# A change to a kernel

A Trainium2 kernel in raw Bass. Each change is traced through the code before it is run; then its result is given, and at the end why.

## The inputs

The reference program's inputs, by name, type and shape:

~~~text
L0_attn_x: float32 [4, 1024, 128]
L0_attn_Wq: float32 [128, 128]
L0_attn_Wk: float32 [128, 128]
L0_attn_Wv: float32 [128, 128]
L0_attn_Wf1: float32 [128, 8]
L0_attn_Wf2: float32 [8, 128]
L0_attn_Wg: float32 [128, 16]
L0_attn_Wo1: float32 [128, 8]
L0_attn_Wo2: float32 [8, 128]
L0_attn_ln_w: float32 [128]
L0_attn_Wout: float32 [128, 128]
L0_ffn_w_router: float32 [16, 128]
L0_ffn_gate_up_proj: float32 [16, 128, 512]
L0_ffn_down_proj: float32 [16, 256, 128]
L0_ffn_w_gate: float32 [256, 128]
L0_ffn_w_up: float32 [256, 128]
L0_ffn_w_down: float32 [128, 256]
~~~

## The kernel

This version passes the check below. Parts that the changes do not touch are left out, as marked.

~~~python
import numpy as np
import concourse.bass as bass
from concourse import mybir
from contextlib import ExitStack
F32 = mybir.dt.float32
I32 = mybir.dt.int32
U32 = mybir.dt.uint32
ALU = mybir.AluOpType
ACT = mybir.ActivationFunctionType
AX = mybir.AxisListType
B, N, D = 4, 1024, 128
H = 16
HD = D // H
C = 32
P = 128
NOUT = (N + 2) // 3
L2 = -(-NOUT // C)
L1 = (N - C * L2) // C
T1 = C * L1
SKIP = (N - NOUT) - T1
NT = L1 + L2
ROWS = 3 * L2
LN_EPS = 1e-5
NORM_EPS = 1e-12
E, F = 16, 256
COLS = P * HD
HALF = COLS // 2
assert T1 + C * L2 == N and SKIP >= 0
U = 2
class Tokens:
    def __init__(self, name, rows, valid):
        self.name, self.rows = name, rows
        self.n = len(rows)
        self.need = (valid - E) // P + E
        self.tiles = -(-self.need // U) * U
        self.groups = [(4 * g, min(4 * g + 4, self.n)) for g in range(-(-self.n // 4))]
class Run:
    def __init__(self, t, first, n, g0, base):
        self.t, self.first, self.n, self.g0, self.base = t, first, n, g0, base
OTHERS = Tokens("others", [j for j in range(ROWS) if j % 3], 2 * B * (N // 3))
MIXED = Tokens("mixed", [j for j in range(ROWS) if j % 3 == 0], B * NOUT)
def row_valid():
    tok = 3 * L2 * (np.arange(P)[:, None] % C) - 3 * SKIP + np.arange(ROWS)[None, :]
    return (tok >= 0) & (tok < N)
def constants():
# ... lines 46 to 62 left out
    parts["prefer"] = np.tile(E - np.arange(E)[None, :], (P, 1))
    parts["steps128"] = np.tile(P * np.arange(OTHERS.n)[None, :], (P, 1))
    parts["tileno"] = np.tile(np.arange(OTHERS.tiles)[None, :], (P, 1))
# ... lines 66 to 70 left out
CONST, AT = constants()
FF, Y, K, PP, VV = range(5)
GROUPS = [(4 * g, min(4 * g + 4, NT)) for g in range(-(-NT // 4))]
QGROUPS = [(4 * g, min(4 * g + 4, L2)) for g in range(-(-L2 // 4))]
NG, NQ = len(GROUPS), len(QGROUPS)
def spread(ap, *shape):
    return ap.to_broadcast([P, *shape])
def build(nc, a, out, xs, ys, scr):
    ctx = ExitStack()
    with ctx:
        def sb(name, shape, dt=F32):
            return ctx.enter_context(nc.sbuf_tensor(name, shape, dt))
        def sem(name):
            return ctx.enter_context(nc.semaphore(name))
        V, S, G, T = nc.vector, nc.scalar, nc.gpsimd, nc.tensor
# ... lines 86 to 117 left out
        lnw = sb("lnw", [P, 1])
        state = sb("state", [P, 2, HALF])
        grown = sb("grown", [P, 3, 2, HALF])
        decayed, work = grown[:, 0], grown[:, 1:3].rearrange("p e h x -> p h e x")
        work_all = grown[:, 1:3].rearrange("p e h x -> p (e h x)")
        uv = sb("uv", [P, 2, 2, HALF])
        ucopy, vterm = uv[:, 0], uv[:, 1]
        mv = sb("mv", [P, NT + L2, 2])
# ... lines 126 to 132 left out
        ps = [ctx.enter_context(nc.psum_tensor(f"ps{i}", [P, 2, HALF], F32)) for i in range(4)]
        bank = [ps[i // 2][:, i % 2, :] for i in range(8)]
        s_cst, s_x, s_xf, s_wa = sem("s_const"), sem("s_x"), sem("s_xf"), sem("s_attn_weights")
        s_zero, s_xfz = sem("s_zeros"), sem("s_xf_zeroed")
        s_st, s_mv, s_sd, s_rs, s_xn = sem("s_stats"), sem("s_mv"), sem("s_std"), sem("s_rstd"), sem("s_xn")
        s_tp, s_xT = sem("s_transposed"), sem("s_xT")
        s_wt, s_wtc, s_wp, s_w = sem("s_wlow_transposed"), sem("s_wlowT"), sem("s_wproduct"), sem("s_wfo")
        s_wge = sem("s_wge")
        s_pj, s_ev, s_sq = sem("s_projected"), sem("s_evicted"), sem("s_ksq")
        s_ss, s_no, s_nm, s_rk, s_rb = sem("s_ss"), sem("s_norm"), sem("s_normmax"), sem("s_rk"), sem("s_rb")
        s_rke = sem("s_rk_spread")
        s_k, s_fk, s_fkk, s_gk = sem("s_k"), sem("s_fk"), sem("s_fkk"), sem("s_gk")
        s_c, s_gc, s_y, s_m, s_p = sem("s_c"), sem("s_gc"), sem("s_y"), sem("s_m"), sem("s_p")
        two = lambda n: [sem(f"{n}{h}") for h in (0, 1)]
        s_state, s_prod, s_red, s_term = two("s_state"), two("s_prod"), two("s_red"), two("s_term")
        s_add, s_dec, s_uc, s_bp, s_ba = two("s_add"), two("s_dec"), two("s_uc"), two("s_bp"), two("s_ba")
        s_usum, s_uterm = two("s_usum"), two("s_uterm")
        s_open, s_bs, s_bc = sem("s_open"), sem("s_bsum"), sem("s_bcopy")
        s_min, s_bin = sem("s_matrices_in"), sem("s_sums_in")
        s_mout, s_bout, s_sout = sem("s_m_out"), sem("s_b_out"), sem("s_s_out")
        s_cm, s_cb, s_ca = sem("s_chain_mul"), sem("s_chain_sums"), sem("s_chain_state")
        s_chout = sem("s_chain_out")
        s_vd, s_q = two("s_vd"), two("s_q")
        s_o, s_og, s_mu, s_od, s_osq, s_dw = (sem("s_o"), sem("s_og"), sem("s_mu"), sem("s_od"), sem("s_osq"),
                                              sem("s_dw"))
        s_var, s_sd2, s_rs2, s_at, s_x1 = sem("s_var"), sem("s_std2"), sem("s_rstd2"), sem("s_at"), sem("s_x1")
        gu = steps[:].rearrange("p a b c -> p (a b c)")[:, 0:E * 2 * F]
        dw = steps[:].rearrange("p a b c -> p (a b c)")[:, E * 2 * F:E * 3 * F]
        wnat = sb("wnat", [P, 7, D])
        wT = sb("wT", [P, 6, P])
        wrT = sb("wrT", [P, E])
        uv_all = uv[:].rearrange("p a b c -> p (a b c)")
        rooms = [early[:, L2 * P:]]
        def take(n, dt=F32):
            k = next(k for k, r in enumerate(rooms) if r.shape[1] >= n)
            piece, rooms[k] = rooms[k][:, 0:n], rooms[k][:, n:]
            return piece if dt == F32 else piece.bitcast(dt)
        fb = {}
        w16, rest = work_all.shape[1] // D, OTHERS.n - work_all.shape[1] // D
# ... lines 172 to 208 left out
        def xT_route(t, g):
            lo, hi = t.groups[g]
            return gateT[:, 0:(hi - lo) * P] if t is OTHERS else work_all[:, lo * P:hi * P]
        def xT_shared(t, g):
            lo, hi = t.groups[g]
            return work_all[:, 0:(hi - lo) * P] if t is OTHERS else work_all[:, lo * P:hi * P]
        at = {OTHERS.name: 4 * P, MIXED.name: MIXED.n * P}
        f_silu = {t.name: work_all[:, at[t.name]:at[t.name] + 4 * P] for t in (OTHERS, MIXED)}
        f_h = {OTHERS.name: work_all[:, 8 * P:16 * P].rearrange("p (k x) -> p k x", k=2),
               MIXED.name: uv_all[:, 0:8 * P].rearrange("p (k x) -> p k x", k=2)}
        left = steps[:].rearrange("p a b c -> p (a b c)")[:, E * 3 * F:L1 * 5 * P]
        assert 4 * U * P <= left.shape[1]
        e_in, e_xT = (left[:, k * 2 * U * P:(k + 1) * 2 * U * P].rearrange("p (b u d) -> p b u d", b=2, u=U)
                      for k in (0, 1))
        e_y = sb("e_y", [P, 2, U, P])
        e_sg = rk[:].rearrange("p (u d) -> p u d", u=U)
        e_h, e_hT = sb("e_h", [P, U, F]), sb("e_hT", [P, U, F])
        b_x, b_h = bank[6][:, 0:U * P], bank[7]
        def b_gu(run, b):
            return (bank[0], bank[1]) if b and run is not RUNS[1] else (bank[4], bank[5])
        def b_y(run):
            return bank[6][:, U * P:] if run is RUNS[1] else bank[2][:, 0:U * P]
        b_gate, b_up, b_tok = (bank[0], bank[2]), (bank[1], bank[3]), bank[7]
        def b_xT(t, g):
            return bank[6] if t is OTHERS else (bank[6], bank[3], bank[0])[g]
        b_rank = {OTHERS.name: (bank[4], bank[5]), MIXED.name: (bank[4], bank[5])}
        s_wf, s_wft, s_wfT = sem("s_ffn_weights"), sem("s_ffn_w_transposed"), sem("s_ffn_wT")
        s_we = sem("s_expert_weights")
        s_xz = sem("s_slots_zeroed")
        s_fst, s_fmv, s_fsd, s_frs, s_fn = (sem("s_f_stats"), sem("s_f_mv"), sem("s_f_std"), sem("s_f_rstd"),
                                            sem("s_f_normed"))
        s_lt, s_lx, s_lg, s_flc = sem("s_r_transposed"), sem("s_r_xT"), sem("s_logits"), sem("s_logits_out")
        s_late, s_shift = sem("s_rows_again"), sem("s_shift")
# ... lines 242 to 252 left out
        SETS = (OTHERS, MIXED)
        GB = {OTHERS.name: 0, MIXED.name: len(OTHERS.groups)}
        TB = {OTHERS.name: 0, MIXED.name: OTHERS.n}
        GA = {OTHERS.name: 0, MIXED.name: len(OTHERS.groups)}
        PARTS = ((0, MIXED.n // 2 + 1), (MIXED.n // 2 + 1, MIXED.n))
        both = OTHERS.tiles // U
        BESIDE = 12
        RUNS = [Run(OTHERS, 0, BESIDE, 0, (0, 0)),
# ... lines 261 to 264 left out
        for lo, hi in GROUPS:
            jobs += [(wqkv[:, 1], lo, hi, K, ACT.Silu), (wqkv[:, 2], lo, hi, VV, ACT.Silu)]
        for lo, hi in QGROUPS:
            jobs.append((wqkv[:, 0], L1 + lo, L1 + hi, None, ACT.Silu))
        for lo, hi in GROUPS:
            jobs += [(wfo[:, 0], lo, hi, FF, ACT.Sigmoid), (wge[:], lo, hi, Y, ACT.Sigmoid)]
        for lo, hi in QGROUPS:
            jobs.append((wfo[:, 1], lo, hi, None, ACT.Sigmoid))
        NJ = len(jobs)
        BEGIN, SHARED_EVERY, PAIRS_FROM, PAIR_EVERY = 3, 5, 33, 3
        NSILU = 2 * NG + NQ
        NOG = len(OTHERS.groups)
        RK_FIRST = 2
        rks, fk_at, fkk_at, gk_at = (early[:, k * 2 * HALF:(k + 1) * 2 * HALF].rearrange("p (b x) -> p b x", b=2)
                                     for k in range(4))
        def at_group(ap, g):
            lo, hi = GROUPS[g]
            return ap[:, g % 2, 0:(hi - lo) * P].rearrange("p (s x) -> p s x", x=P)
        NTP = NG + NQ
        def slot(lo, hi, k):
            return steps[:, lo:hi, k, :]
        def cols(ap, lo, hi):
            return ap[:, lo * P:hi * P].rearrange("p (s x) -> p s x", x=P)
        def psum(b, lo, hi):
            return bank[b][:, 0:(hi - lo) * P].rearrange("p (s x) -> p s x", x=P)
        def rows_of(ap, t, lo, hi):
            if t is MIXED:
                return ap[:, 3 * lo:3 * hi - 2:3, :]
            return ap[:, 3 * lo // 2:3 * hi // 2, :].rearrange("p (r q) d -> p r q d", q=3)[:, :, 1:3, :]
        def tiles_of(ap, t):
            if t is MIXED:
                return ap.rearrange("p (r d) -> p r d", d=D)
            return ap.rearrange("p (r q d) -> p r q d", q=2, d=D)
        def over_pairs(engine, run, pair):
            n = run.n
            looped = (n - 3) // 2 * 2
            with engine.Fori(0, looped // 2) as half:
                i = half * 2
                for k in (0, 1):
                    pair(i, k, 3)
            for k in range(looped, n):
                pair(0, k, n - 1 - k)
        REGION = ((0, L1), (L1, L2))
        def per_col(tile, k, n, h, w):
            x = slice(h * P // 2, (h + 1) * P // 2) if w == HD else slice(0, P)
            ap = steps[:, bass.ds(tile, 1), k:k + n, x].rearrange("p t e x -> p (t e) x")
            return ap.unsqueeze(3).to_broadcast([P, n, P * 4 // w, w])
        def wide(ap, w):
            return ap.rearrange("p (e x w) -> p e x w", e=1, w=w)
        def routed(t):
            return (xs[t.name].rearrange("(m p) d -> p m d", p=P), ys[t.name].rearrange("(m p) d -> p m d", p=P))
        def middle_rows(b):
            n = 3 * SKIP
            return out[b, ROWS - n:(C - 1) * ROWS - n:3, :].rearrange("(g r) d -> g r d", r=L2)
        def pairs_in_out(engine, run):
            x_in, y_out = routed(run.t)
            def load(i, k):
                if type(i) is not int or i + k >= 2:
                    engine.wait_ge(s_et, i + (k + run.g0 - 1))
                elif run.g0:
                    engine.wait_ge(s_et, run.g0)
                engine.dma_start(e_in[:, k % 2], x_in[:, bass.ds(i * U + (k + run.first) * U, U), :]
                             ).then_inc(s_ei[k % 2], 16)
            def pair(i, k, ahead):
                if ahead > 2:
                    load(i, k + 3)
                engine.wait_ge(s_eo, i + (k + run.g0 + 2))
                engine.dma_start(y_out[:, bass.ds(i * U + (k + run.first) * U, U), :], e_y[:, k % 2]
                             ).then_inc(s_ew[k % 2], 16)
# ... lines 334 to 337 left out
        def _(sp):
# ... lines 339 to 345 left out
            for b in range(B):
# ... lines 347 to 351 left out
                last = N - ((C - 1) * ROWS - n)
                sp.dma_start(xf[g0 + C - 1:g0 + C, 0:last, :], a["x"][b:b + 1, N - last:, :]).then_inc(s_xf, 16)
            sp.wait_ge(s_zero, 2)
            sp.wait_ge(s_xn, NT + L2)
            for t in SETS:
                sp.dma_start(xs[t.name].rearrange("(m p) d -> p m d", p=P),
                             zeros[:, 0:D].unsqueeze(1).to_broadcast([P, t.tiles + 1, D])).then_inc(s_xz, 16)
                sp.dma_start(ys[t.name][t.tiles * P:, :], zeros[:, 0:D]).then_inc(s_xz, 16)
            for r in (0, 1):
                if r:
                    for h in (0, 1):
                        sp.wait_ge(s_state[h], L1 + 1)
                        sp.wait_ge(s_bp[h], L1 + 1)
                    sp.dma_start(gu.rearrange("p (e f) -> p e f", e=E), a["gate_up_proj"].rearrange("e p f -> p e f")
# ... lines 366 to 370 left out
                for h in (0, 1):
                    sp.wait_ge(s_state[h], sum(n + 1 for _, n in REGION[:r + 1]))
                sp.dma_start(scr["m"][r].rearrange("(b p) x -> p b x", p=P),
                             state[:].rearrange("p a (b x) -> p (a b) x", b=B // 2)).then_inc(s_mout, 16)
# ... lines 375 to 396 left out
            def load_one(i):
                sp.wait_ge(s_et, i + run.g0)
                sp.dma_start(e_in[:, 0], x_in[:, bass.ds((i + run.first) * U, U), :]).then_inc(s_ei[0], 16)
            def store_one(i):
                sp.wait_ge(s_eo, i + (run.g0 + 2))
                sp.dma_start(y_out[:, bass.ds((i + run.first) * U, U), :], e_y[:, 0]).then_inc(s_ew[0], 16)
# ... lines 403 to 414 left out
            for b in range(B):
                g0 = b * C
                sp.dma_start(out[b:b + 1, 1:ROWS - n, :], xf[g0:g0 + 1, n + 1:, :]).then_inc(s_out, 16)
                for q in (1, 2):
                    sp.dma_start(out[b, ROWS - n + q:(C - 1) * ROWS - n:3, :].rearrange("(g r) d -> g r d", r=L2),
                                 xf[g0 + 1:g0 + C - 1, q::3, :]).then_inc(s_out, 16)
                    sp.dma_start(out[b:b + 1, N - last + q:N:3, :],
                                 xf[g0 + C - 1:g0 + C, q:last:3, :]).then_inc(s_out, 16)
            for part, (lo, hi) in enumerate(PARTS):
                sp.wait_ge(s_fin, 2 + part)
# ... lines 425 to 430 left out
        def _(act):
# ... lines 432 to 442 left out
            act.wait_ge(s_wt, 1)
            S.activation(wlowT[:], bank[7][0:HD, 0:2 * P].rearrange("p (a b) -> p a b", a=2), ACT.Copy).then_inc(s_wtc, 1)
            act.wait_ge(s_wp, 1)
            S.activation(wfo[:], bank[7][:, 0:2 * D].rearrange("p (a b) -> p a b", a=2), ACT.Copy).then_inc(s_w, 1)
            act.wait_ge(s_wft, 1)
            S.activation(wT[:, 0:4], bank[6].rearrange("p (k x) -> p k x", k=4), ACT.Copy).then_inc(s_wfT, 1)
            S.activation(wT[:, 4:6], bank[7][:, 0:2 * P].rearrange("p (k x) -> p k x", k=2), ACT.Copy).then_inc(s_wfT, 1)
            S.activation(wrT[:], bank[7][:, 2 * P:2 * P + E], ACT.Copy).then_inc(s_wfT, 1)
            act.wait_ge(s_mv, NT)
            act.wait_ge(s_zero, 2)
# ... lines 453 to 455 left out
            def copy_xT(n):
                lo, hi = (GROUPS + QGROUPS)[n]
                act.wait_ge(s_tp, n + 1)
                S.activation(cols(xnT if n < NG else xaT, lo, hi), psum(n % 2, lo, hi), ACT.Copy).then_inc(s_xT, 1)
            def route_xT(t, g):
                lo, hi = t.groups[g]
                act.wait_ge(s_lt, GB[t.name] + g + 1)
                S.activation(xT_route(t, g), b_xT(t, g)[:, 0:(hi - lo) * P], ACT.Copy).then_inc(s_lx, 1)
            def logits_out(t):
                act.wait_ge(s_lg, 1 + (t is MIXED))
                S.activation(fb[t.name]["lg"], b_tok[:, 0:t.n * E], ACT.Copy).then_inc(s_flc, 1)
            def score(t):
                act.wait_ge(s_mx, 1 + (t is MIXED))
                S.activation(fb[t.name]["score"], fb[t.name]["mx"], ACT.Sigmoid).then_inc(s_score, 1)
            def row_std(t):
                q = fb[t.name]
                act.wait_ge(s_fmv, TB[t.name] + t.n)
                S.activation(q["rstd"][:], q["mv"][:, :, 1], ACT.Sqrt, bias=eps[:]).then_inc(s_fsd, 1)
            def norm_rows(t, dst, lo, hi, done):
                q = fb[t.name]
                for j in range(lo, hi):
                    S.activation(dst[j], xf[:, t.rows[j]], ACT.Identity, bias=q["shift"][:, j:j + 1],
                                 scale=q["rstd"][:, j:j + 1]).then_inc(done, 1)
            def evict(j):
                _, lo, hi, k, func = jobs[j]
                act.wait_ge(s_pj, j + 1)
                if k is None:
                    dst = cols(qT, lo - L1, hi - L1) if func == ACT.Silu else cols(gateT, lo, hi)
                else:
                    dst = slot(lo, hi, k)
                S.activation(dst, psum(2 + j % 4, lo, hi), func).then_inc(s_ev, 1)
                if k == K:
                    act.wait_ge(s_ev, j + 1)
                    S.activation(slot(lo, hi, PP), slot(lo, hi, K), ACT.Square).then_inc(s_sq, 1)
# ... lines 490 to 499 left out
            def spread_rk(g):
                lo, hi = GROUPS[g]
                act.wait_ge(s_rk, 1 + (g >= RK_FIRST))
                if g >= 2:
                    act.wait_ge(s_rb, g - 1)
                S.activation(at_group(rks, g).rearrange("p s (h i) -> p (s h) i", i=HD),
                             rk[:, lo * H:hi * H].unsqueeze(2).to_broadcast([P, (hi - lo) * H, HD]),
                             ACT.Copy).then_inc(s_rke, 1)
            for g in range(NG):
                evict(NSILU + 2 * g)
# ... lines 510 to 521 left out
            def shared(t):
                for g, (lo, hi) in enumerate(t.groups):
                    n, w = GA[t.name] + g, (hi - lo) * P
                    if t is OTHERS:
                        act.wait_ge(s_ft, n + 1)
                        S.activation(xT_shared(t, g), b_xT(t, g)[:, 0:w], ACT.Copy).then_inc(s_fx, 1)
                    for k in (0, 1):
                        act.wait_ge(s_fgu, 2 * n + k + 1)
                        if n or k:
                            act.wait_ge(s_fh, 2 * n + k)
                        S.activation(f_silu[t.name][:, 0:w], b_gate[k][:, 0:w], ACT.Silu).then_inc(s_fsg, 1)
            act.sem_inc(s_uc[0], 1)
            act.sem_inc(s_uc[1], 1)
            for r, (_, n) in enumerate(REGION):
                base = r * L1
                with act.Fori(0, n) as i:
                    for h in (1, 0):
                        act.wait_ge(s_uterm[h], i + (base + 1))
                        act.wait_ge(s_bp[h], i + (base + 1))
                        S.activation(ucopy[:, h], bank[2 * h + 1], ACT.Copy).then_inc(s_uc[h], 1)
                for h in (0, 1):
                    act.wait_ge(s_bp[h], base + n + 1)
                act.wait_ge(s_bs, 2 * r + 2)
                S.activation(ucopy, ps[2][:], ACT.Copy).then_inc(s_bc, 1)
                if r == 0:
                    logits_out(OTHERS)
                    norm_rows(OTHERS, late, 0, OTHERS.n, s_late)
                    score(OTHERS)
                    act.wait_ge(s_bout, 16)
            act.wait_ge(s_bout, 32)
            def copy_x(run, i, k, b):
                act.wait_ge(s_et, i + (k + run.g0 + 1))
                S.activation(e_xT[:, b], b_x.rearrange("p (u d) -> p u d", u=U), ACT.Copy).then_inc(s_ex, 1)
            def silu(run, i, k, u, b):
                act.wait_ge(s_eg, i * U + ((k + run.g0) * U + u + 1))
                if type(i) is not int or i + k + run.g0:
                    act.wait_ge(s_eh, i * U + ((k + run.g0 - 1) * U + u + 1))
                S.activation(e_sg[:, u], b_gu(run, b)[u][:, 0:F], ACT.Silu).then_inc(s_es, 1)
            def copy_h(run, i, k):
                act.wait_ge(s_eht, i + (k + run.g0 + 1))
                S.activation(e_hT[:], b_h.rearrange("p (u x) -> p u x", u=U), ACT.Copy).then_inc(s_ehc, 1)
            def copy_y(run, i, k, b, written):
                act.wait_ge(s_ey, i + (k + run.g0 + 1))
                act.wait_ge(s_ew[b], written)
                S.activation(e_y[:, b], b_y(run).rearrange("p (u d) -> p u d", u=U), ACT.Copy).then_inc(s_eo, 1)
            def pairs(run):
                def pair(i, k, ahead):
                    if ahead:
                        silu(run, i, k + 1, 0, (k + 1) % 2)
                    copy_h(run, i, k)
                    if ahead:
                        silu(run, i, k + 1, 1, (k + 1) % 2)
                    if ahead > 1:
                        copy_x(run, i, k + 2, k % 2)
                    copy_y(run, i, k, k % 2, i * 8 + 16 * (k // 2 + 1 + run.base[k % 2]))
# ... lines 577 to 586 left out
            def v_term(i, h):
                act.wait_ge(s_red[h], i + NT)
                tile = i + L1
                if h and type(i) is not int:
                    act.reg_add(turn, turn, 1)
                    tile = act.snap(turn, min_val=L1, max_val=NT - 1)
                for v in range(4):
                    ins = S.activation(vterm[:, h].rearrange("p (x v) -> p x v", v=4)[:, :, v],
                                       steps[:, bass.ds(tile, 1), VV, :].rearrange("p a x -> p (a x)"),
                                       ACT.Copy, scale=c["diag8"][:, 4 * h + v:4 * h + v + 1])
                ins.then_inc(s_vd[h], 1)
            def step(i, begins, ends, more=True):
                if ends:
                    for u in range(U):
# ... lines 601 to 635 left out
            for j in range(MIXED.n):
                S.activation(q["scaled"][j], q["rows"][j], ACT.Copy, scale=q["score"][:, j:j + 1]).then_inc(s_sc, 1)
            shared(MIXED)
            pairs(RUNS[2])
# ... lines 640 to 642 left out
            for b in range(B):
                g0 = b * C
                act.dma_start(out[b:b + 1, 0:1, :], xf[g0:g0 + 1, n:n + 1, :]).then_inc(s_ends, 16)
                act.dma_start(out[b:b + 1, N - last:N:3, :], xf[g0 + C - 1:g0 + C, 0:last:3, :]).then_inc(s_ends, 16)
        def pool_tt(dst, src, tile, k, h, w):
            tile = G.snap(tile)
            return G.tensor_tensor(wide(dst, w), wide(src, w), per_col(tile, k, 1, h, w), ALU.mult)
        @block.gpsimd
        def _(pool):
# ... lines 652 to 655 left out
            G.tensor_copy(wge[:].rearrange("p (h i) -> p h i", i=HD),
                          wgs[:].unsqueeze(2).to_broadcast([P, H, HD])).then_inc(s_wge, 1)
            def scatter_tile(t, j):
                q = fb[t.name]
                pool.wait_ge(s_sc, TB[t.name] + j + 1)
                G.indirect_dma_start(xs[t.name], bass.IndirectOffsetOnAxis(ap=q["idx"][:, j:j + 1].bitcast(U32), axis=0),
                                     q["scaled"][j], None).then_inc(s_scat[t.name], 16)
            def scatter(t):
                pool.wait_ge(s_xz, 64)
                pool.wait_ge(s_idx, 1 + (t is MIXED))
                for j in range(t.n):
                    scatter_tile(t, j)
            def gather(t, pairs):
                q = fb[t.name]
                for k in (0, 1):
                    pool.wait_ge(s_ew[k], 16 * (pairs[k] + 1))
                for j in range(t.n):
                    G.indirect_dma_start(q["back"][:, j * D:(j + 1) * D], None, ys[t.name],
                                         bass.IndirectOffsetOnAxis(ap=q["idx"][:, j:j + 1].bitcast(U32), axis=0)
                                         ).then_inc(s_gat[t.name][int(t is MIXED and j >= PARTS[1][0])], 16)
            def last_p(g):
                lo, hi = GROUPS[g]
                pool.wait_ge(s_m, g + 1)
                G.tensor_tensor(slot(lo, hi, PP), slot(lo, hi, PP), slot(lo, hi, Y), ALU.add).then_inc(s_p, 1)
            for g, (lo, hi) in enumerate(GROUPS):
                pool.wait_ge(s_k, g + 1)
                pool.wait_ge(s_ev, NSILU + 2 * g + 2)
                if g >= 2:
                    pool.wait_ge(s_y, g - 1)
                G.tensor_tensor(at_group(fk_at, g), slot(lo, hi, FF), slot(lo, hi, K), ALU.mult).then_inc(s_fk, 1)
                pool.wait_ge(s_fk, g + 1)
                G.tensor_tensor(at_group(fkk_at, g), at_group(fk_at, g), slot(lo, hi, K), ALU.mult).then_inc(s_fkk, 1)
                if g >= 2:
                    last_p(g - 2)
            last_p(NG - 2)
            last_p(NG - 1)
            for h in (0, 1):
                pool.sem_inc(s_bp[h], 1)
            for r, (_, n) in enumerate(REGION):
                base = r * L1
                last = base + n - 1
                def v_times_u(h, tile, n):
                    pool.wait_ge(s_uc[h], n + 1)
                    pool.wait_ge(s_ba[h], n)
                    pool_tt(vterm[:, h], ucopy[:, h], tile, VV, h, HD).then_inc(s_bp[h], 1)
                def add_u_term(h, step):
                    pool.wait_ge(s_uterm[h], step)
                    G.tensor_tensor(decayed[:, h], decayed[:, h], work[:, h, 1], ALU.add).then_inc(s_add[h], 1)
                with pool.Fori(1, n) as i:
                    for h in (1, 0):
                        add_u_term(h, i + base)
                    for h in (1, 0):
                        v_times_u(h, (i * -1) + (last + 1), i + base)
                for h in (1, 0):
                    add_u_term(h, base + n)
                for h in (1, 0):
                    v_times_u(h, base, base + n)
            first = NT + 2
            pool.wait_ge(s_xz, 64)
            pool.wait_ge(s_idx, 1)
            for m in range(1, 2 * C):
                r, i = (m - 1) // C, (m - 1) % C
                pool.wait_ge(s_bin, 32 * (r + 1))
                if m > 2:
                    pool.wait_ge(s_ca, m - 2 + (m - 3) // C + 1)
                G.tensor_copy(ch_pr[:, m % 2, :, :, HD], ch_b[r][:, :, i, :]).then_inc(s_cb, 1)
                if m <= OTHERS.n:
# ... lines 723 to 736 left out
            with pool.Fori(0, L2) as i:
                tile = i + L1
                for h in (0, 1):
                    pool.wait_ge(s_state[h], i + (first + 1))
                    if h:
                        pool.reg_add(turn, turn, 1)
                        tile = pool.snap(turn, min_val=L1, max_val=NT - 1)
                    pool_tt(decayed[:, h], state[:, h], tile, FF, h, 4).then_inc(s_dec[h], 1)
                for h in (0, 1):
                    pool.wait_ge(s_state[h], i + (first + 2))
                    G.tensor_tensor(qs[:, bass.ds(i, 1), h].rearrange("p s x v -> p (s x) v"),
                                    state[:, h].rearrange("p (x v) -> p x v", v=4),
# ... lines 749 to 757 left out
        def _(dve):
            chained = [0]
            def link(ins):
                chained[0] += 1
                ins.then_inc(s_link, 1)
                dve.wait_ge(s_link, chained[0])
            def row_stats(t):
                q, t0 = fb[t.name], TB[t.name]
                if t is MIXED:
                    dve.wait_ge(s_x1, L2)
                for j, row in enumerate(t.rows):
                    V.bn_stats(q["stats"][:, j], xf[:, row]).then_inc(s_fst, 1)
                for j in range(t.n):
                    dve.wait_ge(s_fst, t0 + j + 1)
                    V.bn_aggr(q["mv"][:, j], q["stats"][:, j]).then_inc(s_fmv, 1)
            def row_norm(t):
                q, m = fb[t.name], t is MIXED
                dve.wait_ge(s_fsd, 1 + m)
                V.reciprocal(q["rstd"][:], q["rstd"][:]).then_inc(s_frs, 1)
                dve.wait_ge(s_frs, 1 + m)
                for j, row in enumerate(t.rows):
                    V.tensor_scalar(q["rows"][j], xf[:, row], q["mv"][:, j, 0:1], q["rstd"][:, j:j + 1], ALU.subtract,
                                    ALU.mult).then_inc(s_fn, 1)
            def route(t):
# ... lines 782 to 796 left out
                link(V.tensor_tensor(oh, prefer, q["mw"].unsqueeze(2).to_broadcast(full), ALU.is_equal))
                V.tensor_tensor(oh, oh, c["valid_" + t.name].unsqueeze(2).to_broadcast(full), ALU.mult).then_inc(s_oh, 1)
                V.memset(r_one, 1.0).then_inc(s_link, 1)
                V.memset(r_keep, 1.0).then_inc(s_link, 1)
# ... lines 801 to 829 left out
            def shared_h(t, g, k):
                lo, hi = t.groups[g]
                n, w = GA[t.name] + g, (hi - lo) * P
                dve.wait_ge(s_fsg, 2 * n + k + 1)
                if n and not k:
                    dve.wait_ge(s_fy, n)
                V.tensor_tensor(f_h[t.name][:, k, 0:w], f_silu[t.name][:, 0:w], b_up[k][:, 0:w], ALU.mult).then_inc(s_fh, 1)
            def shared_add(t, g):
                lo, hi = t.groups[g]
                dve.wait_ge(s_fy, GA[t.name] + g + 1)
                V.tensor_tensor(rows_of(xf, t, lo, hi), rows_of(xf, t, lo, hi), tiles_of(b_tok[:, 0:(hi - lo) * D], t),
                                ALU.add).then_inc(s_fa, 1)
            def gate(run, i, k, b):
                if type(i) is not int or i + k + run.g0:
                    dve.wait_ge(s_eht, i + (k + run.g0))
                for u in range(U):
                    dve.wait_ge(s_es, i * U + ((k + run.g0) * U + u + 1))
                    V.tensor_tensor(e_h[:, u], e_sg[:, u], b_gu(run, b)[u][:, F:], ALU.mult).then_inc(s_eh, 1)
# ... lines 848 to 884 left out
            def y_and_p(g):
                lo, hi = GROUPS[g]
                dve.wait_ge(s_c, g + 1)
                V.tensor_tensor(slot(lo, hi, PP), slot(lo, hi, Y), psum(1, lo, hi), ALU.mult).then_inc(s_gc, 1)
                V.tensor_tensor(at_group(gk_at, g), slot(lo, hi, Y), slot(lo, hi, K), ALU.mult).then_inc(s_gk, 1)
                dve.wait_ge(s_gk, g + 1)
                dve.wait_ge(s_gc, g + 1)
                V.scalar_tensor_tensor(slot(lo, hi, Y), at_group(fk_at, g), -1.0, slot(lo, hi, Y), ALU.mult,
                                       ALU.mult).then_inc(s_y, 1)
                V.tensor_tensor(slot(lo, hi, PP), slot(lo, hi, PP), at_group(gk_at, g), ALU.mult).then_inc(s_m, 1)
            for g, (lo, hi) in enumerate(GROUPS):
                dve.wait_ge(s_rb, g + 1)
                V.tensor_tensor(slot(lo, hi, K), slot(lo, hi, K), psum(0, lo, hi), ALU.mult).then_inc(s_k, 1)
                if g >= 2:
                    y_and_p(g - 2)
            y_and_p(NG - 2)
            y_and_p(NG - 1)
            def products(h, tile, ready, w):
                dve.wait_ge(s_state[h], ready)
                st = state[:, h].unsqueeze(1).to_broadcast([P, 2, HALF]).rearrange("p e (x w) -> p e x w", w=w)
                V.tensor_tensor(work[:, h].rearrange("p e (x w) -> p e x w", w=w), st, per_col(tile, Y, 2, h, w),
                                ALU.mult).then_inc(s_prod[h], 1)
            def grow(h, tile, ready):
                dve.wait_ge(s_state[h], ready)
                st = bank[2 * h].unsqueeze(1).to_broadcast([P, 3, HALF]).rearrange("p e (x w) -> p e x w", w=HD)
                V.tensor_tensor(grown[:, :, h].rearrange("p e (x w) -> p e x w", w=HD), st, per_col(tile, FF, 3, h, HD),
                                ALU.mult).then_inc(s_prod[h], 1)
            def update(h, tile, done, w, used=None):
                terms = ps[h][:].rearrange("p e (x w) -> p e x w", w=w)
                dve.wait_ge(s_red[h], done)
                V.tensor_tensor(terms, terms, per_col(tile, K, 2, h, w), ALU.mult).then_inc(s_term[h], 1)
                dve.wait_ge(s_term[h], done)
                dve.wait_ge(s_dec[h], done - NT)
                V.tensor_tensor(decayed[:, h], ps[h][:, 1], decayed[:, h], ALU.add).then_inc(s_add[h], 1)
                dve.wait_ge(s_add[h], done)
                if used is not None:
                    dve.wait_ge(s_q[h], used)
                V.tensor_tensor(state[:, h], ps[h][:, 0], decayed[:, h], ALU.add).then_inc(s_state[h], 1)
            dve.wait_ge(s_ev, NJ)
            for r, (first, n) in enumerate(REGION):
                base = r * L1
                if r:
                    route(OTHERS)
                else:
                    dve.wait_ge(s_p, NG)
                for h in (0, 1):
                    V.tensor_copy(bank[2 * h].rearrange("p (x w) -> p x w", w=HD),
                                  c["diag8"].unsqueeze(1).to_broadcast([P, P // 2, HD])).then_inc(s_state[h], 1)
                last = base + n - 1
                r0 = base + r + 1
                def u_term(h, tile, step):
                    dve.wait_ge(s_usum[h], step)
                    V.tensor_tensor(wide(work[:, h, 1], HD), wide(ps[h][:, 1], HD), per_col(tile, PP, 1, h, HD),
                                    ALU.mult).then_inc(s_uterm[h], 1)
                def y_term(h, tile, step):
                    dve.wait_ge(s_red[h], step)
                    V.tensor_tensor(wide(bank[2 * h], HD), wide(bank[2 * h], HD), per_col(tile, K, 1, h, HD),
                                    ALU.mult).then_inc(s_term[h], 1)
                def next_state(h, step, dst):
                    dve.wait_ge(s_term[h], step)
                    dve.wait_ge(s_add[h], step)
                    V.tensor_tensor(dst, bank[2 * h], decayed[:, h], ALU.add).then_inc(s_state[h], 1)
                for h in (1, 0):
                    grow(h, last, r0)
                with dve.Fori(1, n) as i:
                    tile = (i * -1) + last
                    u_term(1, tile + 1, i + base)
                    y_term(1, tile + 1, i + base)
                    u_term(0, tile + 1, i + base)
                    next_state(1, i + base, bank[2])
                    y_term(0, tile + 1, i + base)
                    grow(1, tile, i + r0)
                    next_state(0, i + base, bank[0])
                    grow(0, tile, i + r0)
                for h in (1, 0):
                    u_term(h, base, base + n)
                    y_term(h, base, base + n)
                if r:
                    dve.wait_ge(s_mout, 16)
                for h in (1, 0):
                    next_state(h, base + n, state[:, h])
            dve.wait_ge(s_score, 1)
            dve.wait_ge(s_late, OTHERS.n)
            dve.wait_ge(s_bs, 4)
            for h in (0, 1):
                dve.wait_ge(s_state[h], NT + 2)
            q = fb[OTHERS.name]
            for j in range(OTHERS.n):
                if j == 4 * HALF // D:
                    dve.wait_ge(s_mout, 32)
                V.tensor_scalar(q["scaled"][j], q["shared"][j], q["score"][:, j:j + 1], None, ALU.mult
                                ).then_inc(s_sc, 1)
            def beside(m):
                if 0 <= m < SHARED_EVERY * NOG:
                    g, at = m // SHARED_EVERY, m % SHARED_EVERY
                    if at in (0, 1):
                        shared_h(OTHERS, g, at)
                    elif at == 3:
                        shared_add(OTHERS, g)
                elif (m - PAIRS_FROM) % PAIR_EVERY == 0 and 0 <= (m - PAIRS_FROM) // PAIR_EVERY < BESIDE:
                    k = (m - PAIRS_FROM) // PAIR_EVERY
                    gate(RUNS[0], 0, k, k % 2)
# ... lines 987 to 989 left out
            for r, n in ((0, C), (1, C - 1)):
# ... lines 991 to 995 left out
                for i in range(n):
                    m = r * C + i + 1
                    dve.wait_ge(s_ca, m + r)
                    V.tensor_tensor(ch_pr[:, m % 2, :, :, 0:HD], ch_m[r][:, :, i, :].rearrange("p j i -> p i j").unsqueeze(1)
                                    .to_broadcast([P, 4, HD, HD]), ch_s[:, :, i, :].rearrange("p j v -> p v j")
                                    .unsqueeze(2).to_broadcast([P, 4, HD, HD]), ALU.mult).then_inc(s_cm, 1)
                    dve.wait_ge(s_cm, m)
                    dve.wait_ge(s_cb, m)
# ... lines 1004 to 1014 left out
            update(0, L1, NT + 1, 4)
            def step(i, ends):
                products(0, i + L1, i + r0, 4)
                update(1, i + (L1 - 1), i + NT, 4, i)
                if ends:
                    gate(RUNS[1], i, -2, 0)
                products(1, i + L1, i + r0, 4)
                update(0, i + L1, i + (NT + 1), 4, i + 1)
# ... lines 1023 to 1029 left out
            for g, (lo, hi) in enumerate(QGROUPS):
                dve.wait_ge(s_o, g + 1)
                if g == 0:
                    dve.wait_ge(s_state[0], NT + 3 + L2)
                    dve.wait_ge(s_state[1], NT + 3 + L2)
                V.tensor_tensor(cols(og, lo, hi), psum(4 + g, lo, hi), cols(gateT, lo, hi), ALU.mult).then_inc(s_og, 1)
            for g, (lo, hi) in enumerate(QGROUPS):
# ... lines 1037 to 1061 left out
            def pair(i, k, ahead):
                if ahead:
                    gate(RUNS[2], i, k + 1, (k + 1) % 2)
# ... lines 1065 to 1070 left out
        def _(pe):
# ... lines 1072 to 1087 left out
            def transposes_x(n):
                lo, hi = (GROUPS + QGROUPS)[n]
                pe.wait_ge(s_xn, hi + (NT if n >= NG else 0))
                if n >= 2:
                    pe.wait_ge(s_xT, n - 1)
                for s in range(lo, hi):
                    src = xr[:, s] if n < NG else xa[:, s]
                    ins = T.transpose(bank[n % 2][:, (s - lo) * P:(s - lo + 1) * P], src, c["ident"])
                ins.then_inc(s_tp, 1)
            def route_transposes(t, g):
                lo, hi = t.groups[g]
                pe.wait_ge(s_fn, TB[t.name] + hi)
                for j in range(lo, hi):
                    ins = T.transpose(b_xT(t, g)[:, (j - lo) * P:(j - lo + 1) * P], fb[t.name]["rows"][j], c["ident"])
                ins.then_inc(s_lt, 1)
            def logits(t, g):
                lo, hi = t.groups[g]
                pe.wait_ge(s_lx, GB[t.name] + g + 1)
                for j in range(lo, hi):
                    ins = T.matmul(b_tok[:, j * E:(j + 1) * E], xT_route(t, g)[:, (j - lo) * P:(j - lo + 1) * P],
                                   wrT[:], start=True, stop=True)
                if g == len(t.groups) - 1:
                    ins.then_inc(s_lg, 1)
            def rank(t):
                pe.wait_ge(s_oh, 1 + (t is MIXED))
                pe.wait_ge(s_flc, 1 + (t is MIXED))
                ranks, totals = b_rank[t.name]
                T.matmul(ranks[:, 0:t.n * E], c["before"], fb[t.name]["oh"], start=True, stop=True)
                T.matmul(totals[:, 0:t.n * E], c["ones"], fb[t.name]["oh"], start=True, stop=True).then_inc(s_rank, 1)
            def project(j):
                w, lo, hi, k, func = jobs[j]
                if j >= 4:
                    pe.wait_ge(s_ev, j - 3)
                src = xaT if k is None and func == ACT.Sigmoid else xnT
                T.matmul(bank[2 + j % 4][:, 0:(hi - lo) * P], w, src[:, lo * P:hi * P],
                         start=True, stop=True).then_inc(s_pj, 1)
            def head_sum(g):
                lo, hi = GROUPS[g]
                pe.wait_ge(s_fkk, g + 1)
                if g:
                    pe.wait_ge(s_gc, g)
                T.matmul(bank[1][:, 0:(hi - lo) * P], c["block"], fkk_at[:, g % 2, 0:(hi - lo) * P],
                         start=True, stop=True).then_inc(s_c, 1)
            def square_sums(g):
                lo, hi = GROUPS[g]
                pe.wait_ge(s_sq, g + 1)
                for s in range(lo, hi):
                    ins = T.matmul(bank[6][:, s * H:(s + 1) * H], steps[:, s, PP], c["heads"], start=True, stop=True)
                if g == NG - 1:
                    ins.then_inc(s_ss, 1)
            def spread_rk(g):
                lo, hi = GROUPS[g]
                pe.wait_ge(s_rke, g + 1)
                if g:
                    pe.wait_ge(s_k, g)
                for s in range(lo, hi):
                    ins = T.matmul(bank[0][:, (s - lo) * P:(s - lo + 1) * P], rks[:, g % 2, (s - lo) * P:(s - lo + 1) * P],
                                   c["ident"], start=True, stop=True)
                ins.then_inc(s_rb, 1)
# ... lines 1147 to 1181 left out
                def transposes(g):
                    lo, hi = t.groups[g]
                    pe.wait_ge(s_late, hi)
                    for j in range(lo, hi):
                        ins = T.transpose(b_xT(t, g)[:, (j - lo) * P:(j - lo + 1) * P], fb[t.name]["shared"][j], c["ident"])
                    ins.then_inc(s_ft, 1)
# ... lines 1188 to 1201 left out
                    if n:
                        pe.wait_ge(s_fa, n)
                    for j in range(lo, hi):
                        at = (j - lo) * P
                        for k in (0, 1):
                            ins = T.matmul(b_tok[:, at:at + D], f_h[t.name][:, k, at:at + P], wT[:, 4 + k], start=(k == 0),
                                           stop=(k == 1))
                    ins.then_inc(s_fy, 1)
            for h in (0, 1):
                pe.sem_inc(s_ba[h], 1)
            pe.wait_ge(s_zero, 1)
            def sums(h, step):
                pe.wait_ge(s_prod[h], step)
                pe.wait_ge(s_uc[h], step)
                T.matmul(bank[2 * h + 1], c["block"], work[:, h, 1], start=True, stop=True).then_inc(s_usum[h], 1)
                T.matmul(bank[2 * h], c["block"], work[:, h, 0], start=True, stop=True).then_inc(s_red[h], 1)
            for r, (_, n) in enumerate(REGION):
                base = r * L1
                if r:
                    pe.wait_ge(s_bc, 1)
                    pe.wait_ge(s_flc, 1)
                    rank(OTHERS)
                    pe.wait_ge(s_idx, 1)
                pe.wait_ge(s_gc, NG)
                for h in (0, 1):
                    T.matmul(bank[4 + h], zeros[:, 0:P], zeros[:], start=True, stop=False)
                def add_sum(h, n):
                    pe.wait_ge(s_bp[h], n)
                    T.matmul(bank[4 + h], c["ident"], vterm[:, h], start=False, stop=False).then_inc(s_ba[h], 1)
                for h in (1, 0):
                    sums(h, base + 1)
# ... lines 1233 to 1244 left out
            def next_experts(run, i, k):
                for u in range(U):
                    pe.reg_mov(now[u], then[u])
                pe.load(then, fb[run.t.name]["te"][0:1, bass.ds(i * 4 + (k + run.first) * 4, U)])
            def x_transposes(run, i, k, b, loaded):
                pe.wait_ge(s_ei[b], loaded)
                for u in range(U):
                    ins = T.transpose(b_x[:, u * P:(u + 1) * P], e_in[:, b, u], c["ident"])
                ins.then_inc(s_et, 1)
            def gate_up(run, i, k, b, u):
                ex = pe.snap(then[u], min_val=0, max_val=E - 1)
                pe.wait_ge(s_ex, i + (k + run.g0 + 1))
                T.matmul(b_gu(run, b)[u], e_xT[:, b, u], gu[:, bass.ds(ex * (2 * F), 2 * F)],
                         start=True, stop=True).then_inc(s_eg, 1)
            def h_transposes(run, i, k):
                for u in range(U):
                    pe.wait_ge(s_eh, i * U + ((k + run.g0) * U + u + 1))
                    for f in (0, 1):
                        ins = T.transpose(b_h[:, (2 * u + f) * P:(2 * u + f + 1) * P],
                                          e_h[:, u, f * P:(f + 1) * P], c["ident"])
                ins.then_inc(s_eht, 1)
            def down(run, i, k, of):
                ex = [pe.snap(r, min_val=0, max_val=E - 1) for r in of]
                pe.wait_ge(s_eo, i + (k + run.g0 + 1))
                pe.wait_ge(s_ehc, i + (k + run.g0 + 1))
                for u in range(U):
                    for f in (0, 1):
                        ins = T.matmul(b_y(run)[:, u * D:(u + 1) * D], e_hT[:, u, f * P:(f + 1) * P],
                                       dw[:, bass.ds(ex[u] * F + f * D, D)], start=(f == 0), stop=(f == 1))
                ins.then_inc(s_ey, 1)
            def pairs(run):
                def loaded(i, k):
                    return i * 8 + 16 * (k // 2 + 1 + run.base[k % 2])
                def pair(i, k, ahead):
                    if ahead:
                        next_experts(run, i, k + 1)
                        gate_up(run, i, k + 1, (k + 1) % 2, 0)
                    h_transposes(run, i, k)
                    if ahead:
                        gate_up(run, i, k + 1, (k + 1) % 2, 1)
                    if ahead > 1:
                        x_transposes(run, i, k + 2, k % 2, loaded(i, k + 2))
                    down(run, i, k, now if ahead else then)
# ... lines 1288 to 1302 left out
            def forward(i, h):
                pe.wait_ge(s_prod[h], i + (NT + 1))
                T.matmul(bank[2 * h + 1], c["block"], work[:, h, 1], start=True, stop=True)
                T.matmul(bank[2 * h], c["block"], work[:, h, 0], start=True, stop=False)
                pe.wait_ge(s_vd[h], i + 1)
                T.matmul(bank[2 * h], c["block"], vterm[:, h], start=False, stop=True).then_inc(s_red[h], 1)
            def step(i, begins, ends):
                forward(i, 0)
                if begins:
# ... lines 1312 to 1328 left out
            def output(g, channels):
                lo, hi = QGROUPS[g]
                for h in (0, 1):
                    pe.wait_ge(s_q[h], hi + 1)
                for v in channels:
                    ins = T.matmul(psum(4 + g, lo, hi), c["sel"][:, v * P:(v + 1) * P], qs[:, lo:hi, v // 4, :, v % 4],
                                   start=(v == 0), stop=(v == HD - 1))
                if channels[-1] == HD - 1:
                    ins.then_inc(s_o, 1)
# ... lines 1338 to 1370 left out
_NAMES = {
# ... lines 1372 to 1377 left out
def kernel(**inputs):
# ... lines 1379 to 1385 left out
    for short, v in arrays.items():
        aps[short] = nc.dram_tensor(short, v.shape, F32, kind="ExternalInput").ap()
    out = nc.dram_tensor("out", (B, N, D), F32, kind="ExternalOutput").ap()
    xs = {t.name: nc.dram_tensor("xs_" + t.name, ((t.tiles + 1) * P, D), F32).ap() for t in (OTHERS, MIXED)}
    ys = {t.name: nc.dram_tensor("ys_" + t.name, ((t.tiles + 1) * P, D), F32).ap() for t in (OTHERS, MIXED)}
    scr = {"m": [nc.dram_tensor(f"chain_m{r}", (B * P, COLS // B), F32).ap() for r in (0, 1)],
           "b": [nc.dram_tensor(f"chain_b{r}", (B * P, COLS // B), F32).ap() for r in (0, 1)],
           "s": nc.dram_tensor("chain_s", (P * HD, C * 4), F32).ap()}
# ... lines 1394 to 1397 left out
~~~

## The check

Each version is built for the chip and then run in the instruction-level simulator with its race detector on. The run must end, and the outputs must be finite and agree with the reference within bounds. A version can fail by a data race, a semaphore race, a deadlock, NaN or inf, wrong values, a read of memory that it has not written, or a refusal by the build. The simulator fills memory that was never written with NaN and refuses most reads of bytes that still belong to an earlier tile. The race detector takes semaphore waits and drains, with what follows from them, as order. Queue order serves between TensorE's matmuls and transposes, except in the row-tile case below; on another engine it does not order a compute instruction's write after an earlier compute instruction's read, whatever the distance. It also counts as data races, when nothing orders them, two engines on one PSUM bank and 32-partition quadrant, reads included; two matmuls from different row tiles of one tiling mode into one bank and quadrant; and two Pool instructions in which different Q7 cores both read or both write the same 16 partitions, the cores being counted from each operand's start partition. A wait on an engine's compute instruction covers its earlier compute instructions. Most reads of SBUF or PSUM bytes last written under another tensor's name are refused, padding included.

## Change 1, to the kernel above

~~~diff
--- before.py
+++ after.py
@@ -147,6 +147,7 @@
         s_state, s_prod, s_red, s_term = two("s_state"), two("s_prod"), two("s_red"), two("s_term")
         s_add, s_dec, s_uc, s_bp, s_ba = two("s_add"), two("s_dec"), two("s_uc"), two("s_bp"), two("s_ba")
         s_usum, s_uterm = two("s_usum"), two("s_uterm")
+        s_rc, s_rd = sem("s_rows_copied"), sem("s_rows_decayed")
         s_open, s_bs, s_bc = sem("s_open"), sem("s_bsum"), sem("s_bcopy")
         s_min, s_bin = sem("s_matrices_in"), sem("s_sums_in")
         s_mout, s_bout, s_sout = sem("s_m_out"), sem("s_b_out"), sem("s_s_out")
@@ -223,6 +224,7 @@
         e_y = sb("e_y", [P, 2, U, P])
         e_sg = rk[:].rearrange("p (u d) -> p u d", u=U)
         e_h, e_hT = sb("e_h", [P, U, F]), sb("e_hT", [P, U, F])
+        rcopy = e_hT[:].rearrange("p u f -> p (u f)")
         b_x, b_h = bank[6][:, 0:U * P], bank[7]
         def b_gu(run, b):
             return (bank[0], bank[1]) if b and run is not RUNS[1] else (bank[4], bank[5])
@@ -535,6 +537,9 @@
             for r, (_, n) in enumerate(REGION):
                 base = r * L1
                 with act.Fori(0, n) as i:
+                    act.wait_ge(s_state[1], i + (base + r + 1))
+                    act.wait_ge(s_rd, i + base)
+                    S.activation(rcopy, bank[2], ACT.Copy).then_inc(s_rc, 1)
                     for h in (1, 0):
                         act.wait_ge(s_uterm[h], i + (base + 1))
                         act.wait_ge(s_bp[h], i + (base + 1))
@@ -700,10 +705,17 @@
                     pool_tt(vterm[:, h], ucopy[:, h], tile, VV, h, HD).then_inc(s_bp[h], 1)
                 def add_u_term(h, step):
                     pool.wait_ge(s_uterm[h], step)
+                    if h:
+                        pool.wait_ge(s_rd, step)
                     G.tensor_tensor(decayed[:, h], decayed[:, h], work[:, h, 1], ALU.add).then_inc(s_add[h], 1)
+                def decay_rows(tile, n):
+                    pool.wait_ge(s_rc, n + 1)
+                    pool_tt(decayed[:, 1], rcopy, tile, FF, 1, HD).then_inc(s_rd, 1)
+                decay_rows(last, base)
                 with pool.Fori(1, n) as i:
                     for h in (1, 0):
                         add_u_term(h, i + base)
+                    decay_rows((i * -1) + last, i + base)
                     for h in (1, 0):
                         v_times_u(h, (i * -1) + (last + 1), i + base)
                 for h in (1, 0):
@@ -904,11 +916,14 @@
                 st = state[:, h].unsqueeze(1).to_broadcast([P, 2, HALF]).rearrange("p e (x w) -> p e x w", w=w)
                 V.tensor_tensor(work[:, h].rearrange("p e (x w) -> p e x w", w=w), st, per_col(tile, Y, 2, h, w),
                                 ALU.mult).then_inc(s_prod[h], 1)
-            def grow(h, tile, ready):
+            def grow(h, tile, ready, regions):
                 dve.wait_ge(s_state[h], ready)
-                st = bank[2 * h].unsqueeze(1).to_broadcast([P, 3, HALF]).rearrange("p e (x w) -> p e x w", w=HD)
-                V.tensor_tensor(grown[:, :, h].rearrange("p e (x w) -> p e x w", w=HD), st, per_col(tile, FF, 3, h, HD),
-                                ALU.mult).then_inc(s_prod[h], 1)
+                lo = 1 if h else 0
+                if h:
+                    dve.wait_ge(s_rc, ready - regions)
+                st = bank[2 * h].unsqueeze(1).to_broadcast([P, 3 - lo, HALF]).rearrange("p e (x w) -> p e x w", w=HD)
+                V.tensor_tensor(grown[:, lo:, h].rearrange("p e (x w) -> p e x w", w=HD), st,
+                                per_col(tile, FF + lo, 3 - lo, h, HD), ALU.mult).then_inc(s_prod[h], 1)
             def update(h, tile, done, w, used=None):
                 terms = ps[h][:].rearrange("p e (x w) -> p e x w", w=w)
                 dve.wait_ge(s_red[h], done)
@@ -945,7 +960,7 @@
                     dve.wait_ge(s_add[h], step)
                     V.tensor_tensor(dst, bank[2 * h], decayed[:, h], ALU.add).then_inc(s_state[h], 1)
                 for h in (1, 0):
-                    grow(h, last, r0)
+                    grow(h, last, r0, r)
                 with dve.Fori(1, n) as i:
                     tile = (i * -1) + last
                     u_term(1, tile + 1, i + base)
@@ -953,9 +968,9 @@
                     u_term(0, tile + 1, i + base)
                     next_state(1, i + base, bank[2])
                     y_term(0, tile + 1, i + base)
-                    grow(1, tile, i + r0)
+                    grow(1, tile, i + r0, r)
                     next_state(0, i + base, bank[0])
-                    grow(0, tile, i + r0)
+                    grow(0, tile, i + r0, r)
                 for h in (1, 0):
                     u_term(h, base, base + n)
                     y_term(h, base, base + n)
~~~

### Trace

1. The diff, hunk by hunk.
   - New semaphores `s_rc`, `s_rd`.
   - `rcopy`: a [P, 512] view of `e_hT`.
   - ACT loop: each trip waits `s_state[1]` and `s_rd`, then copies `bank[2]` to `rcopy` and increments `s_rc`.
   - Pool: `add_u_term(1)` also waits `s_rd`. New `decay_rows` writes `decayed[:, 1]` from `rcopy` times slot FF, once before the loop and once per trip.
   - DVE `grow`: for h=1 it waits `s_rc` and writes only `grown[:, 1:, 1]`, with slots Y and K.
   - The `grow` calls pass `r` as `regions`.

2. Constants. NOUT=342, L2=11, L1=(1024-352)//32=21, NT=32, HALF=512. The regions are (0, 21) and (21, 11).

3. Shapes. `e_hT` is [P, 2, 256], so `rcopy` has 512 columns, like `bank[2]` = `ps[1][:, 0]`. `pool_tt(decayed[:, 1], rcopy, tile, FF, 1, HD)` forms [P, 1, 64, 8] on all sides, with columns 64:128 of `steps`. Every operand is in SBUF, which Pool needs because GpSimd has no PSUM access (the Trainium skill, PSUM page). For DVE, lo=1: `grown[:, 1:, 1]` is [P, 2, 512], `st` repeats the bank twice, and `per_col(tile, FF + 1, 2, 1, HD)` gives slots Y=1 and K=2. These land in `work[:, 1, 0]` and `work[:, 1, 1]` as before. There is one PSUM input. Legal.

4. Is the value the right one? Old `grow(1)` wrote `grown[:, 0, 1]` = state times FF for `tile`. Pool's first call uses tile `last`, trip i uses `last - i`; DVE's `grow(1, tile, ...)` uses the same. At i=1 in region 0 both use 19; at i=20 both use 0. The count is 1 + 20 = 21 = n.

5. Counts in region 0 (base=0, r=0). The initial `tensor_copy` raises `s_state[1]` to 1. ACT trip 0 waits state 1 and rd 0, and makes rc 1. DVE's first `grow` waits rc >= r0 - r = 1. Pool's first `decay_rows` waits rc 1 and makes rd 1. `add_u_term(1, 1)` waits rd 1. DVE trip 1: `next_state(1, 1)` makes state 2; ACT trip 1 waits state 2 and rd 1, and makes rc 2; `grow(1, tile, 2)` waits rc 2; Pool trip 1 waits rc 2 and makes rd 2. Trip 10: state 11, rc 11, rd 11. The last trip, 20, has state 21, rc 21, rd 21; the closing `add_u_term(1, 21)` waits rd 21, and final `next_state` makes state 22.

6. Region 1 (base=21, r=1). The initial copy makes state 23. ACT trip 0 waits 0+21+1+1=23 and rd 21, and makes rc 22. `grow` has ready r0=23 and waits 23-1=22. Pool's first call waits rc 22 and makes rd 22, which `add_u_term(1, 22)` needs. The last trip, 10, reaches rc 32 and rd 32, matching `add_u_term(1, 32)`. The extra state increment between regions is accounted for by `regions`.

7. Can ACT's read of bank 2 meet another engine there? DVE's write of `bank[2]` precedes it through `s_state[1]`. DVE's next access to that bank is `grow(1)`, behind `s_rc`. PE's next write is in `sums(1, ...)`, behind `s_prod[1]` from that `grow`. Meanwhile DVE's `y_term(0)` is on bank 0, PE's `sums(0)` on banks 0 and 1, `add_sum` on 4 and 5. In region 0 the eviction jobs that used bank 2 are behind `s_ev, NJ` before DVE's initial copy. Closed by the two waits.

8. Is `decayed[:, 1]` ordered between Pool and DVE? Write: `decay_rows`. Then Pool's add waits `s_rd`; a wait is needed because Pool program order does not order a read after another instruction's write, and it is there. Then DVE's `next_state(1)` waits `s_add[1]` and reads. The next overwrite waits `s_rc`, which follows ACT's wait on the `s_state[1]` of that very `next_state`. This also orders it after the earlier add. Across the region boundary the same chain runs through state 23, which comes after DVE's `next_state` of region 0 and after `route(OTHERS)` on DVE.

9. Is `rcopy` overwritten while Pool reads it? ACT trip i waits rd >= i+base, that is, all earlier decays complete. ACT trip 0 of region 1 waits rd 21. Later `copy_h` writes `e_hT`: ACT has by then waited `s_bp[h] >= base+n+1`, the last `v_times_u`, which is behind all decays on Pool, and a wait covers the engine's earlier instructions. The first write of `e_hT` precedes its first read through `s_rc`, under the same tensor name.

10. Could the moved Pool wait close a cycle? In trip i Pool stops at rc >= i+base+1 before `v_times_u`. ACT must have ended trip i-1, which needs uterm[1], uterm[0] >= i+base (DVE trip i issues both before `next_state(1)` or straight before it) and bp >= i+base, which the initial `sem_inc` plus earlier `v_times_u` calls give: at i=1, bp=1. Then ACT needs `next_state(1, i+base)`, which needs `s_add[1]`, already issued by Pool, and `s_term[1]` from `sums(1, i+base)`.
    DVE's `grow(1)` waits for the same rc, so it does not depend on Pool's stalled `v_times_u`. PE lines 1233 to 1244 are left out; any `add_sum` of v term i necessarily comes after `sums(h, i+base)`, as ACT's copy of that result feeds it, so no printed line forms a cycle.

11. Does region 1's new dependence of DVE on ACT hang? Before its loop ACT waits `s_bs` 2 and `s_bp` 22 from region 0, `s_lg`, `s_mx`, then `s_bout` 16. `s_mx` belongs to `route(OTHERS)` (partly left out), which DVE runs before the initial copies and so before `grow`. The SP stores depend on state 22 and region 0's sums by the printed waits. DVE's `s_mout` 16 wait is at region 1's end. No wait on something behind `grow` is printed.

12. Region 0's `steps` bytes are reloaded with `gu` by SP after state >= 22 and bp >= 22 on both halves. Pool's decays read FF before its last `v_times_u`, so bp 22 covers them. FF itself was written by ACT evictions, which Pool waited for at `s_ev, NSILU + 2 * g + 2` for every group. Closed.

13. Semaphore races: `s_rc` is raised only by ACT, `s_rd` only by Pool, one per trip, never cleared. The printed semaphores and these two stay short of the 256 on the core, of which some are reserved. Added SBUF: none, since `rcopy` is a view.

14. Weighing: no fault was found in counts, order, shapes or banks. The riskiest new access is ACT's read of `bank[2]` beside DVE's `grow(1)`; `dve.wait_ge(s_rc, ready - regions)` closes it. The residual doubt lies in the left-out PE loop and the left-out scratch placement. The forecast is a pass.

Verdict before the run: it passes the check (chance of passing: 88 in 100).

### Result

The version passed the check. It also gave the right result on a Trainium2 chip.

## Why change 1 passed

A near version failed with a data race:

~~~text
PsumBankConflict: PSUM bank conflict (core 0): Activation READ(ps1) and the earlier DVE READ(ps1) both use PSUM bank 2, partitions 0-31, and nothing orders them: the earlier instruction is DVE instruction #223 and engine Activation is only synchronized with DVE instructions through #222.
Prior Instruction I-2074 : DVE TensorTensor wait:S[s_state1]>=1 out=[dt.float32@grown_set+1536:[[3072, 128], [1024, 2], [1, 512]]] in=[dt.float32@ps1_set:[[1024, 128], [0, 2], [1, 512]], dt.float32@steps_set+12992:[[20480, 128], [128, 2], [1, 64], [0, 8]]] op=AluOpType.mult  update:S[s_prod1]++1
[cut]
~~~

From that version to this one:

~~~diff
--- before.py
+++ after.py
@@ -917,7 +917,9 @@
                 V.tensor_tensor(work[:, h].rearrange("p e (x w) -> p e x w", w=w), st, per_col(tile, Y, 2, h, w),
                                 ALU.mult).then_inc(s_prod[h], 1)
-            def grow(h, tile, ready):
+            def grow(h, tile, ready, regions):
                 dve.wait_ge(s_state[h], ready)
                 lo = 1 if h else 0
+                if h:
+                    dve.wait_ge(s_rc, ready - regions)
                 st = bank[2 * h].unsqueeze(1).to_broadcast([P, 3 - lo, HALF]).rearrange("p e (x w) -> p e x w", w=HD)
                 V.tensor_tensor(grown[:, lo:, h].rearrange("p e (x w) -> p e x w", w=HD), st,
@@ -959,5 +961,5 @@
                     V.tensor_tensor(dst, bank[2 * h], decayed[:, h], ALU.add).then_inc(s_state[h], 1)
                 for h in (1, 0):
-                    grow(h, last, r0)
+                    grow(h, last, r0, r)
                 with dve.Fori(1, n) as i:
                     tile = (i * -1) + last
@@ -967,7 +969,7 @@
                     next_state(1, i + base, bank[2])
                     y_term(0, tile + 1, i + base)
-                    grow(1, tile, i + r0)
+                    grow(1, tile, i + r0, r)
                     next_state(0, i + base, bank[0])
-                    grow(0, tile, i + r0)
+                    grow(0, tile, i + r0, r)
                 for h in (1, 0):
                     u_term(h, base, base + n)
@@ -1228,6 +1230,4 @@
                 pe.wait_ge(s_uc[h], step)
                 T.matmul(bank[2 * h + 1], c["block"], work[:, h, 1], start=True, stop=True).then_inc(s_usum[h], 1)
-                if h:
-                    pe.wait_ge(s_rc, step)
                 T.matmul(bank[2 * h], c["block"], work[:, h, 0], start=True, stop=True).then_inc(s_red[h], 1)
             for r, (_, n) in enumerate(REGION):
~~~

The easiest place to break was the new ACT read `S.activation(rcopy, bank[2], ACT.Copy)`. It waits on the same `s_state[1]` value that releases DVE's `grow(1)`, and both read `bank[2]`.

The deciding rule stands in the check and in the Trainium skill's PSUM page: two engines on one bank and 32-partition quadrant collide, reads included. What keeps the version right is `dve.wait_ge(s_rc, ready - regions)`, which makes `grow(1)` follow ACT's copy.

The near version lacked that wait and instead had `pe.wait_ge(s_rc, step)` before the matmul into the bank. That ordered PE's write after ACT's read but left DVE's read free. Its message names the pair: an Activation read of ps1 against DVE instruction #223, I-2074, which waits only `s_state1` >= 1. Its operand offset, steps+12992, is 20*640 + 128 + 64: tile 20, slot Y, upper half. So it is the first `grow` of region 0.

Dropping the PE wait is safe, because `sums(1, ...)` waits `s_prod[1]`, which `grow(1)` raises after its wait on `s_rc`. The counts fit: 1 - 0 = 1 in region 0, and 23 - 1 = 22 in region 1.

The trace in hindsight. Step 7 decided it: it names DVE's `grow(1)` as the rival reader of bank 2 and closes it with `s_rc`, then carries PE's next write through `s_prod[1]`. Steps 5 and 6 recount correctly: rc and rd reach 21 in region 0 and 32 in region 1, with state 23 starting region 1. Step 10's order also holds, since ACT raises `s_rc` before it waits on `s_bp`, so Pool's stop before `v_times_u` closes no cycle. Steps 10 and 11 rested partly on left-out PE lines and `route`. Step 11's "by the printed waits" holds only for the store that raises `s_mout`: the store that raises `s_bout`, and its wait, are in left-out SP lines. The simulator pass settles the open doubts about that loop and the scratch placement for the check. The chip run gave the right result too.

To carry over. When a change adds a second engine's read of a PSUM bank, check that it is ordered against every other engine's access to that bank and quadrant, reads included: a wait on the next writer alone does not separate two readers released by the same semaphore.
